# A change to a kernel

A Trainium2 kernel in raw Bass. Each change is traced through the code before it is run; then its result is given, and at the end why.

## The kernel

This version passes the check below. Parts that the changes do not touch are left out, as marked.

~~~python
from contextlib import ExitStack
import concourse.bass as bass
from concourse import mybir
P = 128
BANK = 512
ALU = mybir.AluOpType
ACT = mybir.ActivationFunctionType
AX = mybir.AxisListType
F32 = mybir.dt.float32
F16 = mybir.dt.float16
BF16 = mybir.dt.bfloat16
I32 = mybir.dt.int32
# ... lines 13 to 18 left out
H_SCALE = 8.0
ADJ_SCALE = 256.0
SUP_SCALE = 64.0
class Tile:
    def __init__(self, half, odd):
        self.half, self.odd = half, odd
        self.n = half * 2 + odd
        self.fixed = isinstance(half, int)
    def __add__(self, k):
        return Tile(self.half + (self.odd + k) // 2, (self.odd + k) % 2)
    def within(self, a, b):
        return not self.fixed or a <= self.n < b
def fixed(n):
    return Tile(n // 2, n % 2)
def over_tiles(eng, step, first, loop, tail, end):
    for n in range(first, loop):
        step(fixed(n))
    if tail > loop:
        with eng.Fori(loop // 2, tail // 2) as i:
            step(Tile(i, 0))
            step(Tile(i, 1))
    for n in range(tail, end):
        step(fixed(n))
def wait(eng, sem, count):
    if not isinstance(count, int) or count > 0:
        eng.wait_ge(sem, count)
# ... lines 45 to 55 stand in the diff
    LAST = N - (T - 1) * P
    assert D == BANK and T % 2 == 0 and T >= 12 and 96 < LAST < P
    with ExitStack() as ctx:
        def sb(name, shape, dt):
            return ctx.enter_context(nc.sbuf_tensor(name, shape, dt))
        NP = T * P
        mem = {
            "x1": sb("x1", [P, T, D], F32),
            "sup": sb("sup", [P, T * D], F32),
            "work": sb("work", [P, 4 * NP], F32),
            "ident": sb("ident", [P, P], F32),
# ... lines 67 to 97 stand in the diff
        def sem(name):
            return ctx.enter_context(nc.semaphore(name))
        x1, ident, ones, bias = mem["x1"], mem["ident"], mem["ones"], mem["bias"]
        rstd, nmr, rows_out, h, flag = mem["rstd"], mem["nmr"], mem["rows_out"], mem["h"], mem["flag"]
        sup = [mem["sup"][:, k * T * D // 2:(k + 1) * T * D // 2].bitcast(F16)
               .rearrange("p (t d) -> p t d", d=D) for k in range(2)]
        sup_hi, sup_lo = sup
        work = mem["work"]
        adj_raw = [work[:, k * NP:(k + 1) * NP] for k in range(2)]
# ... lines 107 to 114 stand in the diff
        hT_lo = mem["hT"][:, 2 * D:4 * D].rearrange("p (k d) -> p k d", k=2)
        bn6 = sb("bn6", [P, 2, 6], F32)
        mv = sb("mv", [P, 2, 2], F32)
        ve = sb("ve", [P, 2], F32)
# ... lines 119 to 132 stand in the diff
        blank = sem("blank")
        ident_done = sem("ident_done")
        ones_done = sem("ones_done")
        w_hi_done = sem("w_hi_done")
        w_lo_done = sem("w_lo_done")
        linked = sem("linked")
        var_done = sem("var_done")
        root_done = sem("root_done")
        stat_done = sem("stat_done")
        h_done = sem("h_done")
        hT_done = sem("hT_done")
        hhi_done = sem("hhi_done")
        hlo_done = sem("hlo_done")
        sup_done = sem("sup_done")
# ... lines 147 to 155 stand in the diff
        h2_done = sem("h2_done")
        rows_done = sem("rows_done")
        row_ones = sem("row_ones")
# ... lines 159 to 171 stand in the diff
            load_x(fixed(0))
            load_x(fixed(1))
            sp.dma_start(w_raw, w0.rearrange("(c p) n -> p c n", p=P)).then_inc(w_in, 16)
# ... lines 175 to 198 stand in the diff
        @block.gpsimd
        def _(pool):
            nc.gpsimd.memset(ident[:], 0.0).then_inc(blank, 1)
            pool.wait_ge(blank, 1)
            nc.gpsimd.affine_select(out=ident[:], in_=ident[:], compare_op=ALU.not_equal, fill=1.0, base=0,
                                    pattern=[[-1, P]], channel_multiplier=1).then_inc(ident_done, 1)
            pool.wait_ge(bias_in, 16)
            def add_bias(t):
                pool.wait_ge(h_done, t.n + 1)
                nc.gpsimd.tensor_tensor(x1[:, t.n, :], x1[:, t.n, :], bias[:], ALU.add).then_inc(bias_added, 1)
            def add_rows(t):
# ... lines 210 to 215 stand in the diff
        def _(act):
            def root(n, count):
                act.wait_ge(var_done, count)
                nc.scalar.activation(sd[:, 0:n], ve[:, 0:n], ACT.Sqrt).then_inc(root_done, 1)
            def normalize(t):
                act.wait_ge(stat_done, t.half + 1)
                wait(act, hT_done, t.n - 1)
                nc.scalar.activation(h[:, t.odd, :], x1[:, t.n, :], ACT.Relu, bias=nmr[:, bass.ds(t.n, 1)],
                                     scale=rstd[:, bass.ds(t.n, 1)]).then_inc(h_done, 1)
# ... lines 225 to 256 stand in the diff
                nc.scalar.activation(rows_out[:, t.odd, :], x1[:, t.n, :], ACT.Relu,
# ... lines 258 to 271 stand in the diff
        def _(dve):
            def link(ins, count):
                ins.then_inc(linked, 1)
                dve.wait_ge(linked, count)
            def hold():
                nc.vector.memset(held[:], 0.0)
            def statistics(first, n, base):
                hold()
                for k in range(n):
                    ins = nc.vector.bn_stats(bn6[:, k, :], x1[:, first.n + k, :])
                link(ins, base + 1)
                hold()
                for k in range(n):
                    ins = nc.vector.bn_aggr(mv[:, k, :], bn6[:, k, :])
                link(ins, base + 2)
                nc.vector.tensor_scalar(ve[:, 0:n], mv[:, 0:n, 1], EPS, None, ALU.add).then_inc(var_done, 1)
            def scales(first, n, base, count):
                dve.wait_ge(root_done, count)
                link(nc.vector.reciprocal(r0[:, 0:n], sd[:, 0:n]), base + 3)
                link(nc.vector.tensor_tensor(r1[:, 0:n], r0[:, 0:n], r0[:, 0:n], ALU.mult), base + 4)
                link(nc.vector.tensor_tensor(r1[:, 0:n], r1[:, 0:n], ve[:, 0:n], ALU.mult), base + 5)
                link(nc.vector.tensor_scalar(r1[:, 0:n], r1[:, 0:n], -0.5, 1.5, ALU.mult, ALU.add), base + 6)
                link(nc.vector.tensor_tensor(rstd[:, bass.ds(first.n, n)], r0[:, 0:n], r1[:, 0:n], ALU.mult),
                     base + 7)
                nc.vector.scalar_tensor_tensor(out=nmr[:, bass.ds(first.n, n)], in0=mv[:, 0:n, 0], scalar=-1.0,
                                               in1=rstd[:, bass.ds(first.n, n)], op0=ALU.mult,
                                               op1=ALU.mult).then_inc(stat_done, 1)
            LINKS = 7
            nc.vector.memset(x1[96:P, T - 1, :], 0.0)
            for k in range(2):
                ins = nc.vector.memset(adj_raw[k][:, N:NP], 0.0)
            ins.then_inc(padded, 1)
# ... lines 304 to 374 stand in the diff
        @block.tensor
        def _(pe):
            def transpose_h(t):
                pe.wait_ge(h_done, t.n + 1)
                wait(pe, hlo_done, t.n - 1)
                for c in range(C):
                    mm = nc.tensor.transpose(ps_hT[t.odd][:, c * P:(c + 1) * P], h[:, t.odd, c * P:(c + 1) * P],
                                             ident[:])
                mm.then_inc(hT_done, 1)
            def times_w(t):
                pe.wait_ge(hlo_done, t.n + 1)
# ... lines 386 to 417 stand in the diff
                if s.within(-1, T - 1):
                    transpose_h(s + 1)
                if s.fixed and s.n == 0:
# ... lines 421 to 442 stand in the diff
    NP = T * P
    LAST = N - (T - 1) * P
    DK = D // HEADS
    E = pairs.shape[0]
    EROWS = max(r for r in range(1, P + 1) if E % r == 0)
    ECOLS = E // EROWS
    COLS = [(c, min(BANK, NP - c)) for c in range(0, NP, BANK)]
    assert N * N < 1 << 24
    assert DK == 64
    with ExitStack() as ctx:
        def sb(name, shape, dt):
            return ctx.enter_context(nc.sbuf_tensor(name, shape, dt))
        def sem(name):
            return ctx.enter_context(nc.semaphore(name))
        x1, ident, ones = mem["x1"], mem["ident"], mem["ones"]
        rstd, nmr = mem["rstd"], mem["nmr"]
# ... lines 459 to 465 stand in the diff
        x1_tile = mem["h"][:, 1, :]
        h2T = mem["hT"][:, 0:2 * D].bitcast(F32)
        qT = mem["hT"][:, 2 * D:4 * D].bitcast(F32)
        wide = [x1[:].rearrange("p t d -> p (t d)")[:, k * NP:(k + 1) * NP] for k in range(4)]
        bias_of, scale_of, score, factor = wide
        off_diag = mem["bias"][:, 0:P]
        diag = mem["bias"][:, P:2 * P]
        meanT = mem["bias"][:, 2 * P:3 * P]
        bqT = sb("bqT", [P, C], F32)
        bkT = sb("bkT", [P, C], F32)
        pair_ids = sb("pair_ids", [EROWS, ECOLS, 2], I32)
        places = sb("places", [EROWS, ECOLS], U32)
        place = sb("place", [EROWS, 1], U32)
        held = sb("held_scatter", [P, 1], F32)
        top = sb("top", [P, 1], F32)
        minus_top = sb("minus_top", [P, 1], F32)
        total = sb("total", [P, 1], F32)
        share = sb("share", [P, 1], F32)
# ... lines 484 to 490 stand in the diff
        wT_done = sem("wT_done")
        wT_kept = sem("wT_kept")
        h2_made = sem("h2_made")
        h2_kept = sem("h2_kept")
        h2T_done = sem("h2T_done")
        h2T_kept = sem("h2T_kept")
# ... lines 497 to 508 left out
        qh_kept = sem("qh_kept")
# ... lines 510 to 515 left out
        exp_done = sem("exp_done")
        factor_done = sem("factor_done")
        meanT_done = sem("meanT_done")
        meanT_kept = sem("meanT_kept")
        mean_used = sem("mean_used")
# ... lines 521 to 526 stand in the diff
        def _(sp):
            sp.dma_start(pair_ids[:], pairs.rearrange("(p c) k -> p c k", p=EROWS)).then_inc(small_in, 16)
            for k in range(C):
                sp.dma_start(bqT[:, k:k + 1], bq.rearrange("(c p a) -> c p a", p=P, a=1)[k]).then_inc(small_in, 16)
                sp.dma_start(bkT[:, k:k + 1], bk.rearrange("(c p a) -> c p a", p=P, a=1)[k]).then_inc(small_in, 16)
            sp.dma_start(x1_dram[0:(T - 1) * P, :].rearrange("(t p) d -> p t d", p=P),
                         x1[:, 0:T - 1, :]).then_inc(x1_saved, 16)
            sp.dma_start(x1_dram[(T - 1) * P:N, :], x1[0:LAST, T - 1, :]).then_inc(x1_saved, 16)
            for n in range(2 * C):
                w = wk if n < C else wq
                wait(sp, wT_done, n)
                sp.dma_start(w_rows, w[(n % C) * P:(n % C + 1) * P, :]).then_inc(w_rows_in, 16)
            sp.wait_ge(wide_clear, 1)
            with sp.Fori(0, T - 1) as t:
                sp.dma_start(listed_rows[bass.ds(t * P, P), :], score[:, 0:N]).then_inc(zeros_stored, 16)
            sp.dma_start(listed_rows[(T - 1) * P:N, :], score[0:LAST, 0:N]).then_inc(zeros_stored, 16)
            sp.wait_ge(zeros_stored, 16 * T)
            sp.wait_ge(scattered, 16 * ECOLS)
            def tile(t, rows):
                wait(sp, result_done, t)
                for a, b in row_parts(rows):
                    at = bass.ds(t * P + a, b - a)
                    sp.dma_start(bias_of[a:b, 0:N], adj[at, :]).then_inc(tile_in, 16)
                    sp.dma_start(scale_of[a:b, 0:N], listed_rows[at, :]).then_inc(tile_in, 16)
                    sp.dma_start(x1_tile[a:b, :], x1_dram[at, :]).then_inc(tile_in, 16)
                sp.wait_ge(result_done, t + 1)
                for a, b in row_parts(rows):
                    sp.dma_start(out[bass.ds(t * P + a, b - a), :], result[a:b, :]).then_inc(result_stored, 16)
# ... lines 555 to 558 left out
            sp.wait_ge(result_stored, 16 * (T - 1 + len(row_parts(LAST))))
        @block.gpsimd
        def _(pool):
# ... lines 562 to 564 left out
            for block_, fill in ((off_diag, 0.0), (diag, SELF_SCORE)):
                ins = nc.gpsimd.affine_select(out=block_, in_=block_, compare_op=ALU.not_equal, fill=fill, base=0,
                                              pattern=[[-1, P]], channel_multiplier=1)
            ins.then_inc(diag_done, 1)
            pool.wait_ge(places_done, 1)
            pool.wait_ge(zeros_stored, 16 * T)
            def scatter(j):
                wait(pool, scattered, j * 16)
                nc.gpsimd.tensor_copy(place[:], places[:, bass.ds(j, 1)]).then_inc(place_done, 1)
                pool.wait_ge(place_done, j + 1)
                nc.gpsimd.tensor_tensor(held[:], ones[:], ones[:], ALU.mult)
                nc.gpsimd.indirect_dma_start(out=listed_dram, in_=ones[0:EROWS, :], in_offset=None,
                                             out_offset=bass.IndirectOffsetOnAxis(ap=place[:], axis=0)
# ... lines 578 to 583 left out
        def _(act):
            def make_h2(t):
                wait(act, h2T_done, t)
                wait(act, h2_kept, t)
                nc.scalar.activation(h2_tile, x1[:, t, :], ACT.Relu, bias=nmr[:, bass.ds(t, 1)],
                                     scale=rstd[:, bass.ds(t, 1)]).then_inc(h2_made, 1)
                act.wait_ge(h2_made, t + 1)
                nc.scalar.activation(h2[:, t, :], h2_tile, ACT.Copy).then_inc(h2_kept, 1)
# ... lines 592 to 594 left out
            def tile(t):
                act.wait_ge(qh_done, t)
                nc.scalar.activation(h2_tile, h2[:, t, :], ACT.Copy).then_inc(q_tile, 1)
                for head in range(HEADS):
                    act.wait_ge(top_done, t * HEADS + head + 1)
# ... lines 600 to 605 stand in the diff
        def _(dve):
            for n in range(2 * C):
# ... lines 608 to 621 stand in the diff
                                                  bkT[:, c:c + 1], None, ALU.add)
                ins.then_inc(k_kept, 1)
            keep_k(0)
            with dve.Fori(1, T) as t:
                keep_k(t)
            dve.wait_ge(x1_saved, 32)
            dve.wait_ge(h2_kept, T)
            nc.vector.memset(x1[:], 0.0).then_inc(wide_clear, 1)
# ... lines 630 to 632 left out
            def tile(t, loads):
                made = [0]
                def link(ins):
                    made[0] += 1
                    ins.then_inc(chain, 1)
# ... lines 638 to 644 stand in the diff
                    ins = nc.vector.tensor_scalar(qT[:, c * P:(c + 1) * P], ps_P[:, c * P:(c + 1) * P],
                                                  bqT[:, c:c + 1], None, ALU.add)
                ins.then_inc(q_kept, 1)
                dve.wait_ge(tile_in, loads)
                link(nc.vector.tensor_scalar(bias_of, bias_of, 1.0, None, ALU.is_equal))
                link(nc.vector.scalar_tensor_tensor(out=scale_of, in0=scale_of, scalar=float(DK) ** -0.5,
                                                    in1=bias_of, op0=ALU.mult, op1=ALU.mult))
                link(nc.vector.tensor_scalar(bias_of, bias_of, -1.0, MASKED, ALU.add, ALU.mult))
                here = bass.ds(t * P, P)
                nc.vector.tensor_tensor(scale_of[:, here], scale_of[:, here], off_diag, ALU.mult)
                link(nc.vector.tensor_tensor(bias_of[:, here], bias_of[:, here], off_diag, ALU.mult))
                link(nc.vector.tensor_tensor(bias_of[:, here], bias_of[:, here], diag, ALU.add))
# ... lines 657 to 663 stand in the diff
                    link(nc.vector.tensor_tensor(score, score, bias_of, ALU.add))
                    link(nc.vector.tensor_reduce(top[:], score, AX.X, ALU.max))
                    nc.vector.tensor_scalar(minus_top[:], top[:], -1.0, None, ALU.mult).then_inc(top_done, 1)
                    dve.wait_ge(exp_done, t * HEADS + head + 1)
                    link(nc.vector.reciprocal(share[:], total[:]))
                    link(nc.vector.tensor_scalar(share[:], share[:], 1.0 / HEADS, None, ALU.mult))
                    if head == 0:
                        ins = nc.vector.tensor_scalar(factor, score, share[:], None, ALU.mult)
                    else:
                        ins = nc.vector.scalar_tensor_tensor(out=factor, in0=score, scalar=share[:], in1=factor,
                                                             op0=ALU.mult, op1=ALU.add)
                    ins.then_inc(factor_done, 1)
                    dve.wait_ge(factor_done, t * HEADS + head + 1)
                for j in range(T):
                    dve.wait_ge(meanT_done, t * T + j + 1)
                    wait(dve, mean_used, t * T + j)
# ... lines 680 to 686 stand in the diff
            tile(T - 1, 16 * LOADS * (T - 1 + len(row_parts(LAST))))
        @block.tensor
        def _(pe):
            for n in range(2 * C):
                pe.wait_ge(w_rows_in, 16 * (n + 1))
                wait(pe, wT_kept, n)
                for c in range(C):
                    mm = nc.tensor.transpose(ps_T[:, c * P:(c + 1) * P], w_rows[:, c * P:(c + 1) * P], ident[:])
                mm.then_inc(wT_done, 1)
            pe.wait_ge(wT_kept, 2 * C)
            def transpose_h2(done):
                for c in range(C):
                    mm = nc.tensor.transpose(ps_T[:, c * P:(c + 1) * P], h2_tile[:, c * P:(c + 1) * P], ident[:])
                mm.then_inc(done, 1)
            def project(wT, done):
                for c in range(C):
                    for k in range(C):
                        mm = nc.tensor.matmul(ps_P[:, c * P:(c + 1) * P], wT[:, k, c * P:(c + 1) * P],
                                              h2T[:, k * P:(k + 1) * P], start=(k == 0), stop=(k == C - 1))
                mm.then_inc(done, 1)
            def keys(t):
                pe.wait_ge(h2_made, t + 1)
                wait(pe, h2T_kept, t)
                transpose_h2(h2T_done)
                pe.wait_ge(h2T_kept, t + 1)
                wait(pe, k_kept, t)
# ... lines 713 to 717 left out
            pe.wait_ge(h2_kept, T)
            def tile(t):
                pe.wait_ge(q_tile, t + 1)
                wait(pe, qh_kept, t)
                transpose_h2(qh_done)
                pe.wait_ge(qh_kept, t + 1)
                wait(pe, q_kept, t)
                project(wqT, q_done)
                pe.wait_ge(q_kept, t + 1)
                for head in range(HEADS):
# ... lines 728 to 734 stand in the diff
                    wait(pe, meanT_kept, t * T + j)
                    nc.tensor.transpose(ps_M[:, 0:P], factor[:, j * P:(j + 1) * P], ident[:]).then_inc(meanT_done, 1)
# ... lines 737 to 743 stand in the diff
                tile(t)
_INS = ['x', 'adj', 'L0_gnn_weight', 'L0_gnn_bias', 'L1_gnn_rel_pair_index', 'L1_gnn_Wq', 'L1_gnn_bq',
        'L1_gnn_Wk', 'L1_gnn_bk']
def kernel(**inputs):
    import numpy as _np
# ... lines 749 to 753 left out
    for name in _INS:
        a = _np.ascontiguousarray(inputs[name])
        arrays[f"in_{name}_dram"] = a
        args.append(nc.dram_tensor(f"in_{name}_dram", a.shape, _mybir.dt.from_np(a.dtype), kind="ExternalInput").ap())
    args.append(nc.dram_tensor("out_0_dram", inputs['x'].shape, _mybir.dt.float32, kind="ExternalOutput").ap())
# ... lines 759 to 761 left out
~~~

## The check

Each version is built for the chip and then run in the instruction-level simulator with its race detector on. The run must end, and the outputs must be finite and agree with the reference within bounds. A version can fail by a data race, a semaphore race, a deadlock, NaN or inf, wrong values, a read of memory that it has not written, or a refusal by the build. The simulator fills memory that was never written with NaN and refuses most reads of bytes that still belong to an earlier tile.

## Change 1, to the kernel above

~~~diff
--- before.py
+++ after.py
@@ -45,11 +45,6 @@
 def row_parts(rows):
     full = rows - rows % 16
     return [(a, b) for a, b in ((0, full), (full, rows)) if b > a]
-def groups_of(blocks):
-    n = -(-blocks // 4)
-    n += n % 2
-    sizes = [blocks // n + (k < blocks % n) for k in range(n)]
-    return [(sum(sizes[:k]), sizes[k]) for k in range(n)]
 def gnn_kernel(nc, x, adj, w0, b0, pairs, wq, bq, wk, bk, out):
     N, D = x.shape
     T = -(-N // P)
@@ -67,31 +62,28 @@
             "ones": sb("ones", [P, 1], F32),
             "rstd": sb("rstd", [P, T], F32),
             "nmr": sb("nmr", [P, T], F32),
-            "weights": sb("weights", [P, 8 * D], F32),
+            "halves": sb("halves", [P, NP], F32),
+            "weights": sb("weights", [P, 4 * D], F32),
             "rows_out": sb("rows_out", [P, 2, D], F32),
             "h": sb("h", [P, 2, D], F32),
             "hT": sb("hT", [P, 4 * D], F16),
             "bias": sb("bias", [P, D], F32),
             "flag": sb("flag", [1, 1], I32),
         }
-        banks = [ctx.enter_context(nc.psum_tensor(f"bank{k}", [P, BANK], F32)) for k in range(8)]
-        layer0_and_diagonal(nc, mem, banks, x, adj, w0, b0, out)
+        psum = ctx.enter_context(nc.psum_tensor("psum", [P, 8, BANK], F32))
+        layer0_and_diagonal(nc, mem, psum, x, adj, w0, b0, out)
         ones_found = nc.values_load(mem["flag"][0:1, 0:1], min_val=0, max_val=P * NP)
         with nc.If(ones_found > 0):
-            attention_layer(nc, mem, banks, adj, pairs, wq, bq, wk, bk, out)
-def layer0_and_diagonal(nc, mem, banks, x, adj, w0, b0, out):
+            attention_layer(nc, mem, psum, adj, pairs, wq, bq, wk, bk, out)
+def layer0_and_diagonal(nc, mem, psum, x, adj, w0, b0, out):
     N, D = x.shape
     C = D // P
     T = -(-N // P)
     NP = T * P
     LAST = N - (T - 1) * P
-    GROUPS = groups_of(T)
-    G = len(GROUPS)
-    FIRST, LOOP = -4, 2
-    TAIL = T - 6
-    EARLY = {}
-    for g in range(G):
-        EARLY.setdefault(TAIL + g * 6 // G, []).append(g)
+    HALVES = 2
+    S_STEPS = (-4, 2, T - 4, T + 1)
+    M_STEPS = (-1, 2, T - 4, T)
     with ExitStack() as ctx:
         def sb(name, shape, dt):
             return ctx.enter_context(nc.sbuf_tensor(name, shape, dt))
@@ -107,8 +99,10 @@
         at = [work[:, (2 + k) * NP:(3 + k) * NP].bitcast(F16) for k in range(2)]
         at_hi = [a[:, 0:NP] for a in at]
         at_lo = [a[:, NP:2 * NP] for a in at]
-        w_raw = mem["weights"][:, 0:C * D].rearrange("p (c d) -> p c d", c=C)
-        w_halves = mem["weights"][:, C * D:2 * C * D].bitcast(F16)
+        nat_hi, nat_lo = (mem["halves"][:, k * NP // 2:(k + 1) * NP // 2].bitcast(F16) for k in range(2))
+        w_raw = adj_raw[1][:, 0:C * D].rearrange("p (c d) -> p c d", c=C)
+        scaled0 = work[:, 3 * NP:4 * NP]
+        w_halves = mem["weights"][:].bitcast(F16)
         w_hi = w_halves[:, 0:C * D].rearrange("p (c d) -> p c d", c=C)
         w_lo = w_halves[:, C * D:2 * C * D].rearrange("p (c d) -> p c d", c=C)
         hT_hi = mem["hT"][:, 0:2 * D].rearrange("p (k d) -> p k d", k=2)
@@ -119,14 +113,16 @@
         sd = sb("sd", [P, 2], F32)
         r0 = sb("r0", [P, 2], F32)
         r1 = sb("r1", [P, 2], F32)
-        is_one = sb("is_one", [P, max(n for _, n in GROUPS) * P], BF16)
-        ones_seen = sb("ones_seen", [P, T * G], F32)
+        ones_seen = sb("ones_seen", [P, T * HALVES], F32)
         held = sb("held", [P, 1], F32)
         ones_of_row = sb("ones_of_row", [P, 1], F32)
-        ps_hT, ps_sup, ps_adj, ps_acc = banks[0:2], banks[2:4], banks[4:6], banks[6:8]
+        ps_hT, ps_sup, ps_acc = ([psum[:, b + k, :] for k in range(2)] for b in (0, 2, 4))
+        ps_flag = psum[0:1, 6, 0:1]
+        is_one = psum[:, 0:4, :].rearrange("p b n -> p (b n)")[:, 0:NP // HALVES]
         x_in = [sem(f"x_in{k}") for k in range(2)]
         adj_in = [sem(f"adj_in{k}") for k in range(2)]
         stored = [sem(f"stored{k}") for k in range(2)]
+        passed = sem("passed")
         w_in = sem("w_in")
         bias_in = sem("bias_in")
         padded = sem("padded")
@@ -147,9 +143,11 @@
         shi_done = sem("shi_done")
         slo_done = sem("slo_done")
         bias_added = sem("bias_added")
-        adjT_done = sem("adjT_done")
+        scaled0_done = sem("scaled0_done")
         ahi_done = sem("ahi_done")
         alo_done = sem("alo_done")
+        hiT_in = [sem(f"hiT_in{k}") for k in range(2)]
+        loT_in = [sem(f"loT_in{k}") for k in range(2)]
         counted = sem("counted")
         acc_done = sem("acc_done")
         x1_done = sem("x1_done")
@@ -159,13 +157,15 @@
         all_ones = sem("all_ones")
         flag_done = sem("flag_done")
         block = ctx.enter_context(nc.Block())
+        def last(t):
+            return t.fixed and t.n == T - 1
         def parts(t):
-            return row_parts(LAST if t.fixed and t.n == T - 1 else P)
+            return row_parts(LAST if last(t) else P)
         @block.sync
         def _(sp):
             def load_x(t):
                 wait(sp, x_in[t.odd], t.half * 16)
-                if t.fixed and t.n == T - 1:
+                if last(t):
                     sp.wait_ge(padded, 1)
                 for a, b in parts(t):
                     sp.dma_start(x1[a:b, t.n, :], x[bass.ds(t.n * P + a, b - a), :]).then_inc(x_in[t.odd], 16)
@@ -175,24 +175,35 @@
             sp.dma_start(bias[:], b0.rearrange("(a d) -> a d", a=1).broadcast_to([P, D])).then_inc(bias_in, 16)
             over_tiles(sp, load_x, 2, 2, T - 2, T)
             def load_adj(t):
-                wait(sp, adjT_done, (t.n - 1) * G)
-                wait(sp, counted, (t.n - 1) * G)
                 for a, b in parts(t):
                     sp.dma_start(adj_raw[t.odd][a:b, 0:N],
                                  adj[bass.ds(t.n * P + a, b - a), :]).then_inc(adj_in[t.odd], 16)
+            def transpose_adj(t):
+                wait(sp, acc_done, t.n - 1)
+                sp.sem_inc(passed, 1)
+                for made, halves, slots, landed in ((ahi_done, nat_hi, at_hi, hiT_in), (alo_done, nat_lo, at_lo, loT_in)):
+                    sp.wait_ge(made, t.n + 1)
+                    sp.sem_inc(passed, 1)
+                    sp.dma_start_transpose(slots[t.odd].rearrange("p (j i) -> p j i", i=P),
+                                           halves).then_inc(landed[t.odd], 16)
             def store(t):
                 sp.wait_ge(rows_done, t.n + 1)
                 for a, b in parts(t):
                     sp.dma_start(out[bass.ds(t.n * P + a, b - a), :],
                                  rows_out[a:b, t.odd, :]).then_inc(stored[t.odd], 16)
+            sp.wait_ge(padded, 1)
             load_adj(fixed(0))
+            sp.wait_ge(w_lo_done, 1)
             load_adj(fixed(1))
             def step(m):
-                if m.within(0, T - 2):
-                    load_adj(m + 2)
+                if m.within(-1, T - 1):
+                    transpose_adj(m + 1)
+                if m.within(-1, T - 3):
+                    sp.wait_ge(counted, (m.n + 2) * HALVES)
+                    load_adj(m + 3)
                 if m.within(1, T):
                     store(m + -1)
-            over_tiles(sp, step, 0, 2, T - 4, T)
+            over_tiles(sp, step, *M_STEPS)
             store(fixed(T - 1))
             sp.wait_ge(stored[0], 16 * (T // 2))
             sp.wait_ge(stored[1], 16 * (T // 2 - 1 + len(row_parts(LAST))))
@@ -210,6 +221,12 @@
                 pool.wait_ge(h2_done, t.n + 1)
                 nc.gpsimd.tensor_tensor(rows_out[:, t.odd, :], rows_out[:, t.odd, :], x1[:, t.n, :],
                                         ALU.add).then_inc(rows_done, 1)
+            pool.wait_ge(adj_in[0], 16)
+            nc.gpsimd.tensor_scalar(scaled0, adj_raw[0], ADJ_SCALE, None, ALU.mult).then_inc(scaled0_done, 1)
+            pool.wait_ge(scaled0_done, 1)
+            nc.gpsimd.tensor_copy(nat_hi, scaled0).then_inc(ahi_done, 1)
+            pool.wait_ge(ahi_done, 1)
+            nc.gpsimd.tensor_tensor(nat_lo, scaled0, nat_hi, ALU.subtract).then_inc(alo_done, 1)
             over_tiles(pool, add_bias, 0, 0, T, T)
             over_tiles(pool, add_rows, 0, 0, T, T)
         @block.scalar
@@ -225,32 +242,29 @@
             def h_high(t):
                 act.wait_ge(hT_done, t.n + 1)
                 wait(act, sup_done, t.n - 1)
-                nc.scalar.activation(hT_hi[:, t.odd, :], ps_hT[t.odd][:], ACT.Copy,
+                nc.scalar.activation(hT_hi[:, t.odd, :], ps_hT[t.odd], ACT.Copy,
                                      scale=H_SCALE).then_inc(hhi_done, 1)
             def sup_high(t):
                 act.wait_ge(sup_done, t.n + 1)
-                nc.scalar.activation(sup_hi[:, t.n, :], ps_sup[t.odd][:], ACT.Copy,
+                nc.scalar.activation(sup_hi[:, t.n, :], ps_sup[t.odd], ACT.Copy,
                                      scale=SUP_SCALE / (W_SCALE * H_SCALE)).then_inc(shi_done, 1)
-            def adj_high(t, g):
-                b, n = GROUPS[g]
-                act.wait_ge(adjT_done, t.n * G + g + 1)
-                nc.scalar.activation(at_hi[t.odd][:, b * P:(b + n) * P], ps_adj[g % 2][:, 0:n * P], ACT.Copy,
-                                     scale=ADJ_SCALE).then_inc(ahi_done, 1)
+            def adj_high(t):
+                act.wait_ge(adj_in[t.odd], 16 * (t.half + 1) if not last(t) else 16 * (t.half + len(parts(t))))
+                act.wait_ge(hiT_in[1 - t.odd], 16 * (t + 1).half)
+                nc.scalar.activation(nat_hi, adj_raw[t.odd], ACT.Copy, scale=ADJ_SCALE).then_inc(ahi_done, 1)
             def step(s):
-                if s.within(-2, T - 2):
-                    normalize(s + 2)
                 if s.within(-1, T - 1):
                     h_high(s + 1)
-                if s.within(0, T):
-                    sup_high(s)
+                if s.within(1, T + 1):
+                    sup_high(s + -1)
+                if s.within(-3, T - 3):
+                    normalize(s + 3)
                 if s.odd == 0 and s.within(-4, T - 4):
                     root(2, s.half + 3)
-                for g in EARLY.get(s.n, []) if s.fixed else []:
-                    adj_high(fixed(0), g)
-                if s.fixed and s.n == FIRST:
+                if s.fixed and s.n == -4:
                     act.wait_ge(w_in, 16)
                     nc.scalar.activation(w_hi, w_raw, ACT.Copy, scale=W_SCALE).then_inc(w_hi_done, 1)
-            over_tiles(act, step, FIRST, LOOP, TAIL, T)
+            over_tiles(act, step, *S_STEPS)
             def normalize_x1(t):
                 act.wait_ge(stat_done, T // 2 + t.n + 1)
                 wait(act, stored[t.odd], t.half * 16)
@@ -258,14 +272,12 @@
                                      bias=nmr[:, bass.ds(t.n, 1)],
                                      scale=rstd[:, bass.ds(t.n, 1)]).then_inc(h2_done, 1)
             def step2(m):
-                for g in range(G):
-                    if m.within(0, T - 1):
-                        adj_high(m + 1, g)
-                    if g == 1 and m.within(1, T):
-                        root(1, (m + -1).n + T // 2 + 1)
-                    if g == 3 and m.within(1, T):
-                        normalize_x1(m + -1)
-            over_tiles(act, step2, 0, 2, T - 2, T)
+                if m.within(1, T):
+                    root(1, (m + -1).n + T // 2 + 1)
+                    normalize_x1(m + -1)
+                if m.within(-1, T - 2):
+                    adj_high(m + 2)
+            over_tiles(act, step2, *M_STEPS)
             root(1, T + T // 2)
             normalize_x1(fixed(T - 1))
         @block.vector
@@ -304,71 +316,71 @@
             nc.vector.memset(ones[:], 1.0).then_inc(ones_done, 1)
             def h_low(t):
                 dve.wait_ge(hhi_done, t.n + 1)
-                nc.vector.scalar_tensor_tensor(out=hT_lo[:, t.odd, :], in0=ps_hT[t.odd][:], scalar=H_SCALE,
+                nc.vector.scalar_tensor_tensor(out=hT_lo[:, t.odd, :], in0=ps_hT[t.odd], scalar=H_SCALE,
                                                in1=hT_hi[:, t.odd, :], op0=ALU.mult,
                                                op1=ALU.subtract).then_inc(hlo_done, 1)
             def sup_low(t):
                 dve.wait_ge(shi_done, t.n + 1)
-                nc.vector.scalar_tensor_tensor(out=sup_lo[:, t.n, :], in0=ps_sup[t.odd][:],
+                nc.vector.scalar_tensor_tensor(out=sup_lo[:, t.n, :], in0=ps_sup[t.odd],
                                                scalar=SUP_SCALE / (W_SCALE * H_SCALE), in1=sup_hi[:, t.n, :],
                                                op0=ALU.mult, op1=ALU.subtract).then_inc(slo_done, 1)
-            def adj_low(t, g):
-                b, n = GROUPS[g]
-                dve.wait_ge(ahi_done, t.n * G + g + 1)
-                nc.vector.scalar_tensor_tensor(out=at_lo[t.odd][:, b * P:(b + n) * P], in0=ps_adj[g % 2][:, 0:n * P],
-                                               scalar=ADJ_SCALE, in1=at_hi[t.odd][:, b * P:(b + n) * P],
+            def adj_low(t):
+                dve.wait_ge(ahi_done, t.n + 1)
+                dve.wait_ge(loT_in[1 - t.odd], 16 * (t + 1).half)
+                nc.vector.scalar_tensor_tensor(out=nat_lo, in0=adj_raw[t.odd], scalar=ADJ_SCALE, in1=nat_hi,
                                                op0=ALU.mult, op1=ALU.subtract).then_inc(alo_done, 1)
-                wait(dve, counted, t.n * G + g)
-                nc.vector.tensor_scalar(is_one[:, 0:n * P], adj_raw[t.odd][:, b * P:(b + n) * P], 1.0, 0.0,
-                                        ALU.is_equal, ALU.add,
-                                        accum_out=ones_seen[:, bass.ds(t.n * G + g, 1)]).then_inc(counted, 1)
+            def count_ones(t):
+                for k in range(HALVES):
+                    wait(dve, counted, t.n * HALVES + k)
+                    nc.vector.tensor_scalar(is_one, adj_raw[t.odd][:, k * NP // 2:(k + 1) * NP // 2], 1.0, 0.0,
+                                            ALU.is_equal, ALU.add,
+                                            accum_out=ones_seen[:, bass.ds(t.n * HALVES + k, 1)]
+                                            ).then_inc(counted, 1)
             def step(s):
+                if s.within(-1, T - 1):
+                    h_low(s + 1)
+                if s.within(1, T + 1):
+                    sup_low(s + -1)
                 if s.odd == 0 and s.within(-4, T - 4):
                     pair = s + 4
                     dve.wait_ge(x_in[0], 16 * pair.half + 16)
                     dve.wait_ge(x_in[1], 16 * (pair.half + 1) if not (pair.fixed and pair.n == T - 2)
                                 else 16 * (pair.half + len(row_parts(LAST))))
                     statistics(pair, 2, pair.half * LINKS)
-                if s.within(-1, T - 1):
-                    h_low(s + 1)
-                if s.within(0, T):
-                    sup_low(s)
-                if s.odd == 1 and s.within(-3, T - 3):
-                    pair = s + 3
+                if s.odd == 0 and s.within(-4, T - 4):
                     scales(pair, 2, pair.half * LINKS, pair.half + 1)
-                for g in EARLY.get(s.n, []) if s.fixed else []:
-                    adj_low(fixed(0), g)
-                if s.fixed and s.n == FIRST:
+                if s.fixed and s.n == -4:
                     dve.wait_ge(w_hi_done, 1)
                     nc.vector.scalar_tensor_tensor(out=w_lo, in0=w_raw, scalar=W_SCALE, in1=w_hi, op0=ALU.mult,
                                                    op1=ALU.subtract).then_inc(w_lo_done, 1)
-            over_tiles(dve, step, FIRST, LOOP, TAIL, T)
+            over_tiles(dve, step, *S_STEPS)
             def links_before(t):
                 return (t.n + T // 2) * LINKS
             def finish(t):
                 dve.wait_ge(acc_done, t.n + 1)
-                nc.vector.scalar_tensor_tensor(out=x1[:, t.n, :], in0=ps_acc[t.odd][:],
+                nc.vector.scalar_tensor_tensor(out=x1[:, t.n, :], in0=ps_acc[t.odd],
                                                scalar=1.0 / (ADJ_SCALE * SUP_SCALE), in1=x1[:, t.n, :],
                                                op0=ALU.mult, op1=ALU.add).then_inc(x1_done, 1)
                 dve.wait_ge(x1_done, t.n + 1)
                 statistics(t, 1, links_before(t))
             dve.wait_ge(bias_added, T)
             def step2(m):
-                for g in range(G):
-                    if m.within(0, T - 1):
-                        adj_low(m + 1, g)
-                    if g == 0 and m.within(1, T):
-                        finish(m + -1)
-                    if g == 2 and m.within(1, T):
-                        t = m + -1
-                        scales(t, 1, links_before(t), t.n + T // 2 + 1)
+                if m.within(1, T):
+                    t = m + -1
+                    finish(t)
+                    scales(t, 1, links_before(t), t.n + T // 2 + 1)
+                if m.fixed and m.n == -1:
+                    count_ones(fixed(0))
+                if m.within(-1, T - 2):
+                    adj_low(m + 2)
+                    count_ones(m + 2)
                 if m.fixed and m.n == T - 2:
-                    dve.wait_ge(counted, T * G)
+                    dve.wait_ge(counted, T * HALVES)
                     nc.vector.tensor_reduce(ones_of_row[:], ones_seen[:], AX.X, ALU.add).then_inc(row_ones, 1)
                 if m.fixed and m.n == T - 1:
                     dve.wait_ge(all_ones, 1)
-                    nc.vector.tensor_copy(flag[0:1, 0:1], ps_adj[0][0:1, 0:1]).then_inc(flag_done, 1)
-            over_tiles(dve, step2, 0, 2, T - 2, T)
+                    nc.vector.tensor_copy(flag[0:1, 0:1], ps_flag).then_inc(flag_done, 1)
+            over_tiles(dve, step2, *M_STEPS)
             t = fixed(T - 1)
             finish(t)
             scales(t, 1, links_before(t), T + T // 2)
@@ -386,32 +398,22 @@
                 wait(pe, slo_done, t.n - 1)
                 for c in range(C):
                     hi, lo = (v[:, t.odd, c * P:(c + 1) * P] for v in (hT_hi, hT_lo))
-                    nc.tensor.matmul(ps_sup[t.odd][:], hi, w_hi[:, c, :], start=(c == 0), stop=False)
-                    nc.tensor.matmul(ps_sup[t.odd][:], hi, w_lo[:, c, :], start=False, stop=False)
-                    mm = nc.tensor.matmul(ps_sup[t.odd][:], lo, w_hi[:, c, :], start=False, stop=(c == C - 1))
+                    nc.tensor.matmul(ps_sup[t.odd], hi, w_hi[:, c, :], start=(c == 0), stop=False)
+                    nc.tensor.matmul(ps_sup[t.odd], hi, w_lo[:, c, :], start=False, stop=False)
+                    mm = nc.tensor.matmul(ps_sup[t.odd], lo, w_hi[:, c, :], start=False, stop=(c == C - 1))
                 mm.then_inc(sup_done, 1)
-            def transpose_adj(t, g):
-                b, n = GROUPS[g]
-                if g == 0:
-                    tiles = t.half + 1 if not (t.fixed and t.n == T - 1) else t.half + len(row_parts(LAST))
-                    pe.wait_ge(adj_in[t.odd], tiles * 16)
-                wait(pe, alo_done, t.n * G + g - 1)
-                for k in range(n):
-                    mm = nc.tensor.transpose(ps_adj[g % 2][:, k * P:(k + 1) * P],
-                                             adj_raw[t.odd][:, (b + k) * P:(b + k + 1) * P], ident[:])
-                mm.then_inc(adjT_done, 1)
-            def times_support(t, g):
-                b, n = GROUPS[g]
-                if g == 0:
-                    wait(pe, x1_done, t.n - 1)
-                pe.wait_ge(alo_done, t.n * G + g + 1)
-                for j in range(b, b + n):
-                    hi, lo = (v[t.odd][:, j * P:(j + 1) * P] for v in (at_hi, at_lo))
-                    nc.tensor.matmul(ps_acc[t.odd][:], hi, sup_hi[:, j, :], start=(j == 0), stop=False)
-                    nc.tensor.matmul(ps_acc[t.odd][:], hi, sup_lo[:, j, :], start=False, stop=False)
-                    mm = nc.tensor.matmul(ps_acc[t.odd][:], lo, sup_hi[:, j, :], start=False, stop=(j == T - 1))
-                if g == G - 1:
-                    mm.then_inc(acc_done, 1)
+            def times_support(t):
+                wait(pe, x1_done, t.n - 1)
+                pe.wait_ge(hiT_in[t.odd], 16 * (t.half + 1))
+                for j in range(T):
+                    hi = at_hi[t.odd][:, j * P:(j + 1) * P]
+                    nc.tensor.matmul(ps_acc[t.odd], hi, sup_hi[:, j, :], start=(j == 0), stop=False)
+                    nc.tensor.matmul(ps_acc[t.odd], hi, sup_lo[:, j, :], start=False, stop=False)
+                pe.wait_ge(loT_in[t.odd], 16 * (t.half + 1))
+                for j in range(T):
+                    lo = at_lo[t.odd][:, j * P:(j + 1) * P]
+                    mm = nc.tensor.matmul(ps_acc[t.odd], lo, sup_hi[:, j, :], start=False, stop=(j == T - 1))
+                mm.then_inc(acc_done, 1)
             pe.wait_ge(ident_done, 1)
             pe.wait_ge(padded, 1)
             def step(s):
@@ -421,22 +423,17 @@
                     pe.wait_ge(w_lo_done, 1)
                 if s.within(0, T):
                     times_w(s)
-                for g in EARLY.get(s.n, []) if s.fixed else []:
-                    transpose_adj(fixed(0), g)
-            over_tiles(pe, step, FIRST, LOOP, TAIL, T)
+            over_tiles(pe, step, *S_STEPS)
             pe.wait_ge(slo_done, T)
             def step2(m):
-                for g in range(G):
-                    if m.within(0, T - 1):
-                        transpose_adj(m + 1, g)
-                    times_support(m, g)
-                    if g == 0 and m.fixed and m.n == T - 1:
-                        pe.wait_ge(ones_done, 1)
-                        pe.wait_ge(row_ones, 1)
-                        nc.tensor.matmul(ps_adj[0][0:1, 0:1], ones_of_row[:], ones[:], start=True,
-                                         stop=True).then_inc(all_ones, 1)
-            over_tiles(pe, step2, 0, 2, T - 2, T)
-def attention_layer(nc, mem, banks, adj, pairs, wq, bq, wk, bk, out):
+                if m.within(0, T):
+                    times_support(m)
+                if m.fixed and m.n == T - 2:
+                    pe.wait_ge(ones_done, 1)
+                    pe.wait_ge(row_ones, 1)
+                    nc.tensor.matmul(ps_flag, ones_of_row[:], ones[:], start=True, stop=True).then_inc(all_ones, 1)
+            over_tiles(pe, step2, *M_STEPS)
+def attention_layer(nc, mem, psum, adj, pairs, wq, bq, wk, bk, out):
     N, D = out.shape
     C = D // P
     T = -(-N // P)
@@ -459,7 +456,7 @@
         h2 = mem["sup"][:].rearrange("p (t d) -> p t d", d=D)
         kT = mem["work"][:].rearrange("p (c n) -> p c n", c=C)
         wkT = mem["weights"][:, 0:C * D].rearrange("p (c d) -> p c d", c=C)
-        wqT = mem["weights"][:, C * D:2 * C * D].rearrange("p (c d) -> p c d", c=C)
+        wqT = mem["halves"][:, 0:C * D].rearrange("p (c d) -> p c d", c=C)
         w_rows = mem["rows_out"][:, 0, :]
         result = mem["rows_out"][:, 1, :]
         h2_tile = mem["h"][:, 0, :]
@@ -484,7 +481,8 @@
         x1_dram = nc.dram_tensor("x1_rows", [N, D], F32).ap()
         listed_dram = nc.dram_tensor("listed_pairs", [N * N, 1], F32).ap()
         listed_rows = listed_dram.rearrange("(r c) a -> r (c a)", c=N)
-        ps_T, ps_P, ps_S, ps_M, ps_O = banks[0], banks[1], banks[2:4], banks[4], banks[5]
+        ps_T, ps_P, ps_M, ps_O = (psum[:, b, :] for b in (0, 1, 4, 5))
+        ps_S = [psum[:, 2 + k, :] for k in range(2)]
         small_in = sem("small_in")
         x1_saved = sem("x1_saved")
         w_rows_in = sem("w_rows_in")
@@ -521,6 +519,8 @@
         product_done = sem("product_done")
         result_done = sem("result_done")
         result_stored = sem("result_stored")
+        def dots(head, k):
+            return ps_S[(head * len(COLS) + k) % 2]
         LOADS = 3
         block = ctx.enter_context(nc.Block())
         @block.sync
@@ -600,6 +600,7 @@
                     nc.scalar.activation(score[:, :], score[:, :], ACT.Exp, bias=minus_top[:], scale=1.0,
                                          accum_out=total[:]).then_inc(exp_done, 1)
             act.wait_ge(h2T_done, T)
+            act.wait_ge(h2_kept, T)
             with act.Fori(0, T) as t:
                 tile(t)
         @block.vector
@@ -608,14 +609,14 @@
                 dve.wait_ge(wT_done, n + 1)
                 wT, oc = (wkT, n) if n < C else (wqT, n - C)
                 nc.vector.tensor_copy(wT[:, :, oc * P:(oc + 1) * P],
-                                      ps_T[:].rearrange("p (c n) -> p c n", c=C)).then_inc(wT_kept, 1)
+                                      ps_T.rearrange("p (c n) -> p c n", c=C)).then_inc(wT_kept, 1)
             dve.wait_ge(small_in, 16 * (1 + 2 * C))
             nc.vector.scalar_tensor_tensor(out=places[:], in0=pair_ids[:, :, 0], scalar=float(N),
                                            in1=pair_ids[:, :, 1], op0=ALU.mult, op1=ALU.add).then_inc(places_done, 1)
             def keep_k(t):
                 dve.wait_ge(h2T_done, t + 1)
                 wait(dve, k_done, t)
-                nc.vector.tensor_copy(h2T, ps_T[:]).then_inc(h2T_kept, 1)
+                nc.vector.tensor_copy(h2T, ps_T).then_inc(h2T_kept, 1)
                 dve.wait_ge(k_done, t + 1)
                 for c in range(C):
                     ins = nc.vector.tensor_scalar(kT[:, c, bass.ds(t * P, P)], ps_P[:, c * P:(c + 1) * P],
@@ -638,7 +639,7 @@
                     dve.wait_ge(chain, t * LINKS + made[0])
                 dve.wait_ge(qh_done, t + 1)
                 wait(dve, q_done, t)
-                nc.vector.tensor_copy(h2T, ps_T[:]).then_inc(qh_kept, 1)
+                nc.vector.tensor_copy(h2T, ps_T).then_inc(qh_kept, 1)
                 dve.wait_ge(q_done, t + 1)
                 wait(dve, dots_done, t * HEADS * len(COLS))
                 for c in range(C):
@@ -657,7 +658,7 @@
                 for head in range(HEADS):
                     for k, (c, n) in enumerate(COLS):
                         dve.wait_ge(dots_done, (t * HEADS + head) * len(COLS) + k + 1)
-                        ins = nc.vector.tensor_tensor(score[:, c:c + n], ps_S[k % 2][:, 0:n], scale_of[:, c:c + n],
+                        ins = nc.vector.tensor_tensor(score[:, c:c + n], dots(head, k)[:, 0:n], scale_of[:, c:c + n],
                                                       ALU.mult)
                         ins.then_inc(dots_used, 1)
                     dve.wait_ge(dots_used, (t * HEADS + head + 1) * len(COLS))
@@ -680,7 +681,7 @@
                     nc.vector.tensor_copy(meanT, ps_M[:, 0:P]).then_inc(meanT_kept, 1)
                 dve.wait_ge(mean_used, (t + 1) * T)
                 wait(dve, result_stored, t * 16)
-                nc.vector.tensor_tensor(result, ps_O[:], x1_tile, ALU.add).then_inc(result_done, 1)
+                nc.vector.tensor_tensor(result, ps_O, x1_tile, ALU.add).then_inc(result_done, 1)
             tile(0, 16 * LOADS)
             with dve.Fori(1, T - 1) as t:
                 tile(t, (t + 1) * 16 * LOADS)
@@ -728,7 +729,7 @@
                     c, lanes = head * DK // P, slice(head * DK % P, head * DK % P + DK)
                     for k, (col, n) in enumerate(COLS):
                         wait(pe, dots_used, (t * HEADS + head) * len(COLS) + k - 1)
-                        nc.tensor.matmul(ps_S[k % 2][:, 0:n], qT[lanes, c * P:(c + 1) * P],
+                        nc.tensor.matmul(dots(head, k)[:, 0:n], qT[lanes, c * P:(c + 1) * P],
                                          kT[lanes, c, col:col + n], start=True, stop=True).then_inc(dots_done, 1)
                 pe.wait_ge(factor_done, (t + 1) * HEADS)
                 for j in range(T):
@@ -737,7 +738,7 @@
                     pe.wait_ge(meanT_kept, t * T + j + 1)
                     if j == 0:
                         wait(pe, result_done, t)
-                    mm = nc.tensor.matmul(ps_O[:], meanT, h2[:, j, :], start=(j == 0), stop=(j == T - 1))
+                    mm = nc.tensor.matmul(ps_O, meanT, h2[:, j, :], start=(j == 0), stop=(j == T - 1))
                     mm.then_inc(mean_used, 1)
             tile(0)
             with pe.Fori(1, T) as t:
~~~

### Trace

1. Hunks in order.
- `groups_of` removed.
- New `halves` buffer, `weights` cut to 4·D, eight bank tensors become one `psum`.
- Step ranges become `S_STEPS` and `M_STEPS`.
- `w_raw` moves onto `adj_raw[1]`, `scaled0` onto `work[3NP:4NP]`, which is also `at[1]`.
- `is_one` moves to PSUM banks 0-3, `ps_acc` to banks 4-5, `ps_flag` to bank 6.
- `adjT_done` goes; `hiT_in`, `loT_in`, `scaled0_done` and `passed` come.
- SP gains DMA transposes, Pool splits adj tile 0, ACT and DVE split later tiles into single buffers `nat_hi` and `nat_lo`, PE loses `transpose_adj`.
- Attention: `wqT` into `halves`, psum slices, `dots`, and one added ACT wait.

2. Weight staging. The DMA of `w0` fills `adj_raw[1][:, 0:2048]`. ACT reads it into `w_hi`, and DVE reads it after `w_hi_done`. `sp.wait_ge(w_lo_done, 1)` stands before `load_adj(fixed(1))`, so the reload follows both reads. The pad memset on columns N:NP stays clear of the staging when N ≥ 2048; N is not printed. The space total cannot be formed for the same reason.

3. Is `is_one` in banks 0-3 safe against the first phase? DVE's last `sup_low(T-1)` waited for `shi_done` T, so ACT's reads and PE's writes of `ps_sup` are finished. `h_low` waited for `hhi_done`, which covers `ps_hT`. PE's later writes go to banks 4, 5 and 6. The output is fp32, legal in PSUM for VectorE. Closed by those waits.

4. `count_ones(fixed(0))` has no `adj_in` wait on DVE. The cover is `dve.wait_ge(bias_added, T)`: Pool increments it in `add_bias`, after `pool.wait_ge(adj_in[0], 16)` and after its own tile-0 split. So Pool's reads of `adj_raw[0]` also precede the reload, which waits `counted` ≥ 2.

5. DMA transposes. The input is [P, NP] f16, the output [P, T, P]; with block j transposed into slot j this matches `at_hi[t.odd][:, j*P:(j+1)*P]` as lhsT. The Trainium skill's DMA page allows 2-byte transposes into SBUF from a hardware-DGE queue, and warns about two streams; both transposes here come from SP, one stream. Slot reuse: `wait(sp, acc_done, t.n - 1)` means tile t-2 has been multiplied. `scaled0` lies under `at[1]`: `transpose_adj(1)` follows SP's `alo_done` ≥ 1 wait from tile 0, after Pool's last read. Closed.

6. Deadlock trip.
- SP m=-1: transposes 0 (Pool feeds it), waits `counted` 2, loads 2. DVE m=-1 counts 0, does `adj_low(1)`, counts 1.
- m=0: SP needs `ahi_done` 2, `alo_done` 2, `counted` 4; ACT and DVE supplied them at m=-1.
- m=1: SP needs `acc_done` 1 from PE m=0, then `ahi_done` 3 and `alo_done` 3 (ACT and DVE m=0), `counted` 6, then `store(0)` after `finish(0)`.
- A middle m=4: `transpose_adj(5)` needs `acc_done` 4, PE's m=3, and `ahi_done` 6 from ACT m=3.
- Last: tile T-1 is split at m=T-3, so `counted` reaches 2T before DVE's reduction at m=T-2.
No cycle appears. In the S phase, DVE at s=-4 waits `root_done` 1, which ACT gives at s=-4 before `w_hi`.

7. Who reads `nat_hi` before each overwrite? There are two readers: the hi transpose, and the low split (`in1=nat_hi` on DVE, or Pool's `tensor_tensor(nat_lo, scaled0, nat_hi, ALU.subtract)` for tile 0). The writer `adj_high(t)` waits only `adj_in[t.odd]` and `hiT_in[1 - t.odd]` ≥ 16·(t+1).half. For t=1 that is `hiT_in[0]` ≥ 16; for t=2, `hiT_in[1]` ≥ 16. These counts correctly cover the transpose reader. Is the low split covered too?

8. Middle trip, m ≥ 1. ACT first runs `root` and `normalize_x1(m-1)`, whose `stat_done` wait is fed by DVE's `scales(m-1)` at step m. DVE issued `adj_low(m+1)` at step m-1, ahead of that chain, and its queue is strict FIFO. So `adj_high(m+2)` follows `adj_low(m+1)`. Ordered.

9. m=0. `if m.within(1, T)` is false for ACT, so `adj_high(2)` has only its own waits.
- `adj_in[0]` ≥ 32 comes from `load_adj(2)`, issued after `counted` ≥ 2, which is `count_ones(0)`. That instruction precedes `adj_low(1)` in DVE's order and says nothing of its end.
- `hiT_in[1]` ≥ 16 comes from the hi half of `transpose_adj(1)`: its `acc_done` wait has count 0 and is skipped, then it waits `ahi_done` ≥ 2. The wait for `alo_done` ≥ 2 stands after that DMA is issued.
So nothing makes ACT's write of `nat_hi` for tile 2 follow DVE's `adj_low(1)` read. `adj_low(1)` itself waits for `ahi_done` 2 and `loT_in[0]` ≥ 16, so it can be held back while the hi transpose lands.

10. m=-1, the same question for Pool. `adj_high(1)` waits `adj_in[1]` ≥ 16, issued after `w_lo_done`, and `hiT_in[0]` ≥ 16, which needs only `ahi_done` ≥ 1. Pool's subtract raises `alo_done`, which SP waits for only after issuing the hi DMA. Could ACT inherit an order from the S phase? Its waits there are `stat_done`, `hT_done`, `sup_done`, `var_done` and `w_in`; none descends from Pool after `ident_done`. `bias_added` would, but only DVE waits for it. Tile 1's write of `nat_hi` is therefore also unordered with Pool's read of it.

11. Is `nat_lo` equally exposed? `adj_low(t)` waits `loT_in[1 - t.odd]`, and the lo transpose is its only reader. Pool's write for tile 0 precedes via `alo_done` 1. Ordered. The increments of `ahi_done` by Pool and then ACT are ordered through `hiT_in[0]`, and those of `alo_done` through `loT_in[0]`.

12. Attention. `dots(head, k)` alternates over the running index, matching `dots_used ... + k - 1`; every head's full use is waited within the tile. `wqT` reuses `halves` after the layer. `act.wait_ge(h2_kept, T)` only adds order. Nothing found.

13. Weighing. The two early trips leave `nat_hi` overwritten by ACT with no semaphore path from the low-split reader: Pool's subtract for tile 0, and DVE's `adj_low(1)`. The likely timing puts the reads first, so values would probably survive, but the missing order holds on every schedule. The forecast is a data race report, with Pool's read against `adj_high(1)` met first. The remaining doubt is whether the detector judges by order or by actual overlap.

Verdict before the run: it fails with a data race (chance of passing: 30 in 100).

### Result

The version failed with a semaphore race.

~~~text
SemaphoreRace: DVE (I-726) waits for semaphore $101 x_in1 >= 208, which can be met by SP (I-101) (incremented it to 208) and also by SP (I-102) (incremented it to 224): on hardware the wait may pass after either.
~~~

## Trying a fix

The message says DVE's wait for `x_in1` >= 208 can also be met by the increment to 224. Tile T-1 is odd and loaded in two parts: I-101 brings 208, I-102 brings 224. So T is 26, and pair T-2 has half 12. `statistics` needs 16 * (12 + 2) = 224, but that branch requires `pair.fixed`. With `S_STEPS` the loop runs s = 2 to T-5, so `pair = s + 4` reaches T-2 symbolically and waits 16 * (12 + 1) = 208. The change set this off by raising the tail from T-6 to T-4. The repair must make s = T-6 a fixed step. `M_STEPS` keeps its last tile outside its loop. Separately, steps 9 and 10 stand: `adj_high(t)` lacks an `alo_done` wait, added here too.

~~~diff
--- before.py
+++ after.py
@@ -83,5 +83,5 @@
     LAST = N - (T - 1) * P
     HALVES = 2
-    S_STEPS = (-4, 2, T - 4, T + 1)
+    S_STEPS = (-4, 2, T - 6, T + 1)
     M_STEPS = (-1, 2, T - 4, T)
     with ExitStack() as ctx:
@@ -252,4 +252,5 @@
                 act.wait_ge(adj_in[t.odd], 16 * (t.half + 1) if not last(t) else 16 * (t.half + len(parts(t))))
                 act.wait_ge(hiT_in[1 - t.odd], 16 * (t + 1).half)
+                act.wait_ge(alo_done, t.n)
                 nc.scalar.activation(nat_hi, adj_raw[t.odd], ACT.Copy, scale=ADJ_SCALE).then_inc(ahi_done, 1)
             def step(s):
~~~

Step T-6 becomes fixed, so the last pair waits for 224 and both loads count; T-6 is even and above 2, so the loop halves stay whole. `alo_done` >= t orders ACT's write of `nat_hi` after Pool's subtract or DVE's `adj_low(t-1)`. Neither waits for `adj_high(t)`, so no cycle appears, and the next `alo_done` increment follows ACT's wait through `ahi_done`. The remaining risk is a hidden fault in the transposes or left-out lines; passing is likely. Chance of passing: 83 in 100.

The patched version failed with a data race.

~~~text
RaceCondition: Single-core race (core 0)
WRITE(psum) without proper synchronization with prior op READ(psum) which is DVE instruction #225, but this WRITE is only synchronized with DVE instructions through #224.
Prior Instruction I-884 : DVE TensorScalarPtr wait:S[shi_done]>=25 out=[dt.float16@sup_set+25600:[[26624, 128], [1, 512]]] in=[dt.float32@psum_set+1024:[[4096, 128], [1, 512]], 0.125, dt.float16@sup_set+12288:[[26624, 128], [1, 512]]] op0=AluOpType.mult reverse0=False op1=AluOpType.subtract reverse1=False apply_transpose=False is_tensor_scalar_addr=False is_scalar_tensor_tensor=True is_tensor_tensor_scan=False negate_second_output=False  update:S[slo_done]++1
[cut]
~~~

### A second try, on top of the first

The run shows no `x_in1` race any more; another fault that it hid now shows. The prior read is DVE's `sup_low(24)` (`shi_done` >= 25), reading `ps_sup[0]` in bank 2. The message is cut before the write, which is most likely the first `is_one` of `count_ones(fixed(0))`: the change spread `is_one` over banks 0-3. By then DVE's `sup_low(25)` has waited `shi_done` 26, which follows `sup_done` 26, and PE's `times_w(25)` had waited only `slo_done` 24, that is `sup_low(23)`, matching #224. So nothing orders the write after `sup_low(24)` or `sup_low(25)`; queue order is not accepted. Step 3 missed DVE's own last reads. The repair must supply a completion wait, `slo_done` >= T, before DVE's second phase.

~~~diff
--- before.py
+++ after.py
@@ -366,4 +366,5 @@
                 statistics(t, 1, links_before(t))
             dve.wait_ge(bias_added, T)
+            dve.wait_ge(slo_done, T)
             def step2(m):
                 if m.within(1, T):
~~~

`slo_done` reaches T with `sup_low(T-1)`, already ahead of the wait in DVE's queue, so it cannot block and no later increment can meet it. It covers the last reads of banks 2 and 3; `hlo_done` T, waited for by `times_w(T-1)`, covers banks 0 and 1. Later `is_one` writes wait for `counted`. The doubt left is whether the cut write is another one, or a further race lies in the second phase or the attention layer. Chance of passing: 80 in 100.

The patched version passed the check.

The passing run confirms that the second message's race is gone once DVE waits for `slo_done` >= T; the patched version was not run on a chip. That wait gives up DVE's freedom to enter the second phase behind its own last `sup_low` reads. ACT's `alo_done` wait adds order only for tiles 1 and 2; from tile 3 on, step 8 found that order already there. No run tested it alone, so its need rests on steps 9 and 10.

## Why change 1 failed

The rule for the first fault: a wait for at least a count races with an increment that it did not count when that increment can meet it in place of one that it counted and is ordered neither after the wait nor after the increments that it counted. I-102 is issued right behind I-101 with no wait between them, and nothing holds it back until DVE has waited. The earlier kernel had the same special case and was protected by `TAIL = T - 6`. The Trainium skill's DMA page says two DMAs in flight that share a semaphore can satisfy a wait before one has landed, so a chip could compute statistics on stale rows.

The rule for the second fault comes from its message too: a DVE write over a buffer that DVE itself read earlier needs a wait or an explicit drain that covers that read, and the check accepted no queue order in its place. Before the change `is_one` was an SBUF buffer of its own, sharing no bank with `ps_sup`. The message is cut before the write, but PE waits for `slo_done` T before its second phase, so of the printed writes only those of `is_one` reach bank 2 after `sup_low(24)` without that wait.

The trace in hindsight. Step 1 noted that the step ranges changed, but no step ran the S phase to its last loop trip. Step 6 ran the M phase and touched the S phase only at s = -4. The unvisited line is `dve.wait_ge(x_in[1], 16 * (pair.half + 1) if not (pair.fixed and pair.n == T - 2)`. No step checked that the special case stays reachable once the loop end has moved.

Step 13 ranked the `nat_hi` overwrite first, though this S-phase wait comes earlier. By the printed waits that overwrite is a further fault, but no run reported it, because the check stopped earlier and the first patch already held `act.wait_ge(alo_done, t.n)`.

Step 3 closed the reuse of banks 0-3 by the waits on ACT and PE. It took `sup_low(T-1)` having waited for its input as the end of the matter and named no wait for DVE's own last reads of `ps_sup`. The second run showed that a wait or an explicit drain is needed, and the patched version has the wait.

To carry over. When a change moves the end of a hardware loop, run its last trip with real numbers and check that every special case guarded by `fixed` still falls in the unrolled tail, above all a wait for a tile loaded by two DMAs on one semaphore. When a buffer moves onto memory that an earlier phase used, name a wait or an explicit drain that covers each last reader, the writing engine's own included.
